# Weight prefetch pacing in stage 1, and the softmax-weight handoff with its transposes on TensorE in stage 3

A Trainium2 kernel in raw Bass, reviewed for correctness before it was run.

## The reference

~~~python
import numpy as np
import jax
import jax.numpy as jnp
def _softmax(x, axis=-1):
    return jax.nn.softmax(x, axis=axis)
def _gelu(x):
    return jax.nn.gelu(x, approximate=True)
def _silu(x):
    return jax.nn.silu(x)
def _sigmoid(x):
    return jax.nn.sigmoid(x)
def _layernorm(x, axis=-1, eps=1e-05):
    m = jnp.mean(x, axis=axis, keepdims=True)
    v = jnp.var(x, axis=axis, keepdims=True)
    return (x - m) / jnp.sqrt(v + eps)
def _scatter_add(tgt, idx, src, axis=0):
    return tgt.at[idx].add(src)
def _segment_sum(src, seg, n):
    return jax.ops.segment_sum(src, seg, n)
kernel_name = 'mk_rec_standalone_d1_rec_r8_c9d8d2'
def setup_inputs(seed: int=0):
    np.random.seed(seed)
    _w = jnp.asarray
    def _rec_inputs():
        import jax
        import jax.numpy as jnp
        _rk = jax.random.key(seed)
        r_x = -0.0002422 + 0.999987 * jax.random.normal(jax.random.fold_in(_rk, 1), (2048, 50, 32), jnp.float32)
        return r_x
    r_x = _rec_inputs()
    def _L0_rec_setup():
        import jax, jax.numpy as jnp
        import numpy as np
        B, N, D, T, HOPS = (2048, 50, 32, 2, 1)
        key = jax.random.key(seed)
        ks = jax.random.split(key, 12)
        s = 0.05
        return {'x': jax.random.normal(ks[0], (B, N, D), jnp.float32), 'masker_param': jax.random.normal(ks[1], (T, N * D, N * N), jnp.float32) * s, 'masker_bias': jax.random.normal(ks[2], (T, N * N), jnp.float32) * s, 'weight': jax.random.normal(ks[3], (HOPS, D, D), jnp.float32) * s, 'w_ih': jax.random.normal(ks[4], (3 * D, D), jnp.float32) * s, 'w_hh': jax.random.normal(ks[5], (3 * D, D), jnp.float32) * s, 'b_ih': jax.random.normal(ks[6], (3 * D,), jnp.float32) * s, 'b_hh': jax.random.normal(ks[7], (3 * D,), jnp.float32) * s, 'bn_gamma': jnp.ones((T * N * D,), jnp.float32), 'bn_beta': jnp.zeros((T * N * D,), jnp.float32), 'ln_gamma': jnp.ones((T, N, D), jnp.float32), 'ln_beta': jnp.zeros((T, N, D), jnp.float32), 'attn_w': jax.random.normal(ks[8], (1, D), jnp.float32) * s, 'attn_b': jax.random.normal(ks[9], (1,), jnp.float32) * s}
    _L0_rec_all = _L0_rec_setup()
    _L0_rec_in = {k: v for k, v in _L0_rec_all.items() if k in ('masker_param', 'masker_bias', 'weight', 'w_ih', 'w_hh', 'b_ih', 'b_hh', 'bn_gamma', 'bn_beta', 'ln_gamma', 'ln_beta', 'attn_w', 'attn_b')}
    del _L0_rec_all
    return {'r_x': r_x, 'L0_rec_masker_param': _L0_rec_in['masker_param'], 'L0_rec_masker_bias': _L0_rec_in['masker_bias'], 'L0_rec_weight': _L0_rec_in['weight'], 'L0_rec_w_ih': _L0_rec_in['w_ih'], 'L0_rec_w_hh': _L0_rec_in['w_hh'], 'L0_rec_b_ih': _L0_rec_in['b_ih'], 'L0_rec_b_hh': _L0_rec_in['b_hh'], 'L0_rec_bn_gamma': _L0_rec_in['bn_gamma'], 'L0_rec_bn_beta': _L0_rec_in['bn_beta'], 'L0_rec_ln_gamma': _L0_rec_in['ln_gamma'], 'L0_rec_ln_beta': _L0_rec_in['ln_beta'], 'L0_rec_attn_w': _L0_rec_in['attn_w'], 'L0_rec_attn_b': _L0_rec_in['attn_b']}
def reference(r_x, L0_rec_masker_param, L0_rec_masker_bias, L0_rec_weight, L0_rec_w_ih, L0_rec_w_hh, L0_rec_b_ih, L0_rec_b_hh, L0_rec_bn_gamma, L0_rec_bn_beta, L0_rec_ln_gamma, L0_rec_ln_beta, L0_rec_attn_w, L0_rec_attn_b):
    import jax
    import jax.numpy as jnp
    def _L0_rec_ref(x, masker_param, masker_bias, weight, w_ih, w_hh, b_ih, b_hh, bn_gamma, bn_beta, ln_gamma, ln_beta, attn_w, attn_b):
        import jax, jax.numpy as jnp
        import numpy as np
        B, N, D, T, HOPS = (2048, 50, 32, 2, 1)
        b, n, d = x.shape
        t = masker_param.shape[0]
        fusion = x.reshape(b, n * d)
        adj = jnp.einsum('bn,tnm->btm', fusion, masker_param) + masker_bias
        adj = jax.nn.relu(adj).reshape(b, t, n, n)
        adj = adj / (adj.sum(axis=-1, keepdims=True) + 1e-06)
        h = jnp.broadcast_to(x[:, None], (b, t, n, d))
        for i in range(weight.shape[0]):
            m = jnp.einsum('btnd,de->btne', h, weight[i])
            m = jnp.einsum('btnm,btmd->btnd', adj, m)
            gates = m @ w_ih.T + b_ih + h @ w_hh.T + b_hh
            r, z, ng = jnp.split(gates, 3, axis=-1)
            r = jax.nn.sigmoid(r)
            z = jax.nn.sigmoid(z)
            ng = jnp.tanh(r * ng)
            h = (1.0 - z) * ng + z * h
        xr = h.reshape(b, t * n * d)
        mu = xr.mean(axis=0)
        var = xr.var(axis=0)
        xr = (xr - mu) / jnp.sqrt(var + 1e-05) * bn_gamma + bn_beta
        h = xr.reshape(b, t, n, d)
        lmu = h.mean(axis=(1, 2, 3), keepdims=True)
        lvar = h.var(axis=(1, 2, 3), keepdims=True)
        h = (h - lmu) / jnp.sqrt(lvar + 1e-05) * ln_gamma + ln_beta
        scores = jnp.squeeze(h @ attn_w.T + attn_b, -1)
        w = jax.nn.softmax(scores, axis=-1)
        out = jnp.einsum('btn,btnd->btd', w, h)
        return out.reshape(b, t * d)
    y = _L0_rec_ref(r_x, L0_rec_masker_param, L0_rec_masker_bias, L0_rec_weight, L0_rec_w_ih, L0_rec_w_hh, L0_rec_b_ih, L0_rec_b_hh, L0_rec_bn_gamma, L0_rec_bn_beta, L0_rec_ln_gamma, L0_rec_ln_beta, L0_rec_attn_w, L0_rec_attn_b)
    return y
_drawn_inputs = setup_inputs
def setup_inputs(seed=0):
    import zlib
    import numpy as np
    out = dict(_drawn_inputs(seed))
    spreads = {'L0_rec_bn_gamma': (1.0, 0.2),
     'L0_rec_bn_beta': (0.0, 0.1),
     'L0_rec_ln_gamma': (1.0, 0.2),
     'L0_rec_ln_beta': (0.0, 0.1)}
    factors = {'L0_rec_masker_param': 4.958,
     'L0_rec_masker_bias': 8.0,
     'L0_rec_b_ih': 5.531,
     'L0_rec_b_hh': 5.806}
    for name, (base, spread) in spreads.items():
        noise = np.random.default_rng([zlib.crc32(name.encode()), seed]).standard_normal(out[name].shape)
        drawn = base * np.exp(spread * noise) if base else spread * noise
        out[name] = jnp.asarray(drawn.astype(out[name].dtype))
    for name, factor in factors.items():
        out[name] = (out[name] * factor).astype(out[name].dtype)
    return out
~~~

## The kernel before

This version passed the check below.

Parts that the change does not touch are left out, as marked.

~~~python
import concourse.bass as bass
from concourse import mybir
from contextlib import ExitStack
fp32 = mybir.dt.float32
fp32r = mybir.dt.float32r
ALU = mybir.AluOpType
ACT = mybir.ActivationFunctionType
AX = mybir.AxisListType
B, N, D, T = 2048, 50, 32, 2
TN = T * N
P = 128
TILES = B // P
KX = N * D
KF = KX // P
KR = KX - KF * P
assert 2 * KR == P
KC = KF + 1
BIAS_HI = KR + 32
KLAST = BIAS_HI + 1
GN = 10
GW = GN * N
GROUPS = T * N // GN
BLK = 8
BLOCKS = TILES // BLK
ITERS = BLOCKS * GROUPS
MPAD = 64
PAIRS = GN // 2
EPS_ROW = 1e-6
EPS = 1e-5
UNITS = [(u, min(u + 2, KC)) for u in range(0, KC, 2)]
NU = len(UNITS)
T_AT = 3
BANK = 512
QB = 4
ROUNDS = 32 // QB
RC = QB * TN
XPARTS = 4
XG = 32 // XPARTS
TPARTS = 4
TC = TN // TPARTS
LAST_V = 3 * TN // 5
R_G, Z_G, N_G = 0, 1, 2
FQ = P // D
FC = TN // FQ
F = TN * D
CB = 4
CW = CB * P
QC = (FC + 3) // 4
QR = FQ * QC
def wait(eng, sem, value):
    if not (isinstance(value, int) and value <= 0):
        eng.wait_ge(sem, value)
def stage1(nc, psum, xT, W, adjT, ident_d):
    with ExitStack() as ctx:
        sb = lambda name, shape, dt=fp32: ctx.enter_context(nc.sbuf_tensor(name, shape, dt))
        sem = lambda name: ctx.enter_context(nc.semaphore(name))
# ... lines 57 to 61 left out
        w_raw = sb("w_raw", [P, KC + 1, GW])
        ident = sb("ident_sb", [P, P])
        u = sb("u", [P, 2, GN, N])
        an = sb("an", [P, 2, PAIRS, 2, MPAD])
        rows = sb("rows", [P, 3, GN])
        at = sb("at", [P, 2, PAIRS, P])
        x_loaded, ident_loaded = sem("x_loaded"), sem("ident_loaded")
        w_loaded = [sem(f"w_loaded{i}") for i in range(NU)]
        x_hi_ready, x_ready = sem("x_hi_ready"), sem("x_ready")
        w_hi_ready, w_ready, w_used = sem("w_hi_ready"), sem("w_ready"), sem("w_used")
        mm_done, u_ready, an_ready = sem("mm_done"), sem("u_ready"), sem("an_ready")
        tr_done, at_ready = sem("tr_done"), sem("at_ready")
# ... lines 74 to 83 left out
        def _(sp):
            def load_x(bt):
                if bt >= 1:
                    sp.wait_ge(x_ready, bt)
                sp.dma_start(x_raw[:, 0:KC, :], xT_main[:, :, bt * P:(bt + 1) * P]).then_inc(x_loaded, 16)
                sp.dma_start(x_raw[0:KLAST, KC, :],
                             xT[KC * P:KC * P + KLAST, bt * P:(bt + 1) * P]).then_inc(x_loaded, 16)
            def load_w(i, group, after):
                k0, k1 = UNITS[i]
                if after is not None:
                    sp.wait_ge(w_ready, after)
                cols = bass.ds(group * GW, GW)
                sp.dma_start(w_raw[:, k0:k1, :], W_main[:, k0:k1, cols]).then_inc(w_loaded[i], 16)
                if i == NU - 1:
                    sp.dma_start(w_raw[0:KLAST, KC, :], W[KC * P:KC * P + KLAST, cols]).then_inc(w_loaded[i], 16)
            def store_tile(c, c2, tile, group):
                sp.wait_ge(at_ready, c + 1)
                for half in range(2):
                    sp.dma_start(adjT[tile, :, bass.ds(group * GN + half * PAIRS, PAIRS), :],
                                 at[MPAD * half:MPAD * half + N, c2, :, :]).then_inc(at_stored[c2], 16)
            load_x(0)
            for i in range(NU):
                load_w(i, 0, None)
                if i == 0:
                    sp.dma_start(ident[:, :], ident_d).then_inc(ident_loaded, 16)
            for blk in range(BLOCKS):
                for it, group in p1_iters(sp, blk):
                    for w in range(BLK):
                        if isinstance(it, int) and it == 0 and w + 1 < BLK:
                            load_x(w + 1)
                        if w == 1 and not (isinstance(it, int) and it == ITERS - 1):
                            nxt = 0 if isinstance(it, int) and it % GROUPS == GROUPS - 1 else group + 1
                            for i in range(NU):
                                load_w(i, nxt, it * NU + i + 1)
                        c = it * BLK + w
                        if w > 0:
                            store_tile(c - 1, (w - 1) % 2, blk * BLK + w - 1, group)
                        elif not (isinstance(it, int) and it == 0):
                            if isinstance(it, int) and it % GROUPS == 0:
                                store_tile(c - 1, 1, blk * BLK - 1, GROUPS - 1)
                            else:
                                store_tile(c - 1, 1, blk * BLK + BLK - 1, group - 1)
                        if isinstance(it, int) and it == GROUPS - 1 and blk + 1 < BLOCKS:
                            load_x(BLK + w)
            store_tile(ITERS * BLK - 1, 1, TILES - 1, GROUPS - 1)
            sp.wait_ge(at_stored[0], 32 * (ITERS * BLK // 2))
            sp.wait_ge(at_stored[1], 32 * (ITERS * BLK // 2))
        def split_x_hi(act, bt):
            act.wait_ge(x_loaded, 32 * (bt + 1))
            if bt >= BLK:
                act.wait_ge(mm_done, (GROUPS - 1) * BLK + bt - BLK + 1)
            cols = bass.ts(bt % BLK, P)
            nc.scalar.copy(x_hi[:, 0:KF, cols], x_raw[:, 0:KF, :])
            nc.scalar.copy(x_hi[0:KLAST, KF, cols], x_raw[0:KLAST, KC, :])
            nc.scalar.copy(x_lo[:, KF, cols], x_raw[:, KF, :]).then_inc(x_hi_ready, 1)
        def split_x_lo(dve, bt):
            dve.wait_ge(x_hi_ready, bt + 1)
            cols = bass.ts(bt % BLK, P)
            nc.vector.tensor_tensor(x_lo[:, 0:KF, cols], x_raw[:, 0:KF, :], x_hi[:, 0:KF, cols].bitcast(fp32), ALU.subtract)
            nc.vector.tensor_tensor(x_lo[KR:P, KF, cols], x_raw[KR:P, KF, :], x_lo[KR:P, KF, cols].bitcast(fp32),
                                    ALU.subtract).then_inc(x_ready, 1)
        def split_w_hi(act, i, it):
            act.wait_ge(w_loaded[i], (it + 1) * (32 if i == NU - 1 else 16))
            if not (isinstance(it, int) and it == 0):
                if i == NU - 1:
                    act.wait_ge(mm_done, it * BLK)
                else:
                    act.wait_ge(w_used, (it - 1) * (NU - 1) + i + 1)
            k0, k1 = UNITS[i]
            if i == NU - 1:
                nc.scalar.copy(w_lo[0:KLAST, KF, :], w_raw[0:KLAST, KC, :])
            nc.scalar.copy(w_hi[:, k0:k1, :], w_raw[:, k0:k1, :]).then_inc(w_hi_ready, 1)
        def split_w_lo(dve, i, it):
            dve.wait_ge(w_hi_ready, it * NU + i + 1)
            k0, k1 = UNITS[i]
            if i < NU - 1:
                nc.vector.tensor_tensor(w_lo[:, k0:k1, :], w_raw[:, k0:k1, :],
                                        w_hi[:, k0:k1, :].bitcast(fp32), ALU.subtract).then_inc(w_ready, 1)
            else:
                nc.vector.tensor_tensor(w_lo[0:BIAS_HI, KF, :], w_raw[0:BIAS_HI, KC, :],
                                        w_lo[0:BIAS_HI, KF, :].bitcast(fp32), ALU.subtract).then_inc(w_ready, 1)
        @block.scalar
        def _(act):
            def relu(c, c2, start=False):
                act.wait_ge(mm_done, c + 1)
                if not start:
                    act.wait_ge(an_ready, c - 1)
                nc.scalar.activation(u[:, c2].rearrange("p n m -> p (n m)"), mm_out(c2), ACT.Relu).then_inc(u_ready, 1)
# ... lines 172 to 243 left out
        def _(pe):
            def transposes(c, c2, start=False):
# ... lines 246 to 248 left out
                for q in range(PAIRS):
                    last = nc.tensor.transpose(tr_out(c2)[:, q * P:(q + 1) * P],
                                               an[:, c2, q].rearrange("p h m -> p (h m)"), ident[:, :])
                last.then_inc(tr_done, 1)
            def window(it, w, blk, c, start=False, bank_free=False, none_before=False):
                pe.wait_ge(x_ready, blk * BLK + w + 1)
# ... lines 255 to 257 left out
                for i, (k0, k1) in enumerate(UNITS):
                    if w == 0:
                        pe.wait_ge(w_ready, it * NU + i + 1)
                    for k in range(k0, k1):
                        if k < KF:
# ... lines 263 to 268 left out
                    if i == NU - 1:
                        last.then_inc(mm_done, 1)
                    elif w == BLK - 1:
                        last.then_inc(w_used, 1)
                    if none_before and i == NU - 1:
                        pe.wait_ge(ident_loaded, 16)
# ... lines 275 to 296 left out
def stage2(nc, psum, ins, adjT, hF, stats):
    with ExitStack() as ctx:
        sb = lambda name, shape, dt=fp32: ctx.enter_context(nc.sbuf_tensor(name, shape, dt))
        sem = lambda name: ctx.enter_context(nc.semaphore(name))
# ... lines 301 to 340 left out
        S = 2 * ROUNDS
# ... lines 342 to 350 left out
        def _(sp):
# ... lines 352 to 374 left out
            load_adj(0, 0)
            sp.dma_start(ident[:], ins["ident"]).then_inc(ident_loaded, 16)
            load_xg(1, 1)
            load_adj(1, 1)
# ... lines 379 to 385 left out
        def _(act):
# ... lines 387 to 389 left out
            def x_hi(it, r, k):
                if k == 0:
                    act.wait_ge(xg_loaded[r], (it + 1) * 16)
                    wait(act, gate_done[Z_G], it * S if r else it * S - ROUNDS)
                g = slice(k * XG, (k + 1) * XG)
                nc.scalar.copy(xg_hi[:, r, g], xg[:, r, g]).then_inc(xg_hi_ready, 1)
# ... lines 396 to 398 left out
            def evacuate(tile, n):
                act.wait_ge(turned, tile * len(batches) + n + 1)
                if n == 0:
                    wait(act, hC_stored, 16 * tile)
                c0, c1 = batches[n]
                nc.scalar.copy(hC[:, c0:c1, :].rearrange("p c b -> p (c b)"),
                               turn_bank[:, 0:(c1 - c0) * P]).then_inc(hC_ready, 1)
            def turn(it, more):
                for s in range(S):
# ... lines 408 to 410 left out
                    if s + 1 < S or more:
                        wait(act, gate_done[Z_G], it * S + s)
                        m_halves(it + (s + 1) // S, (s + 1) % S)
                    k = s % ROUNDS - (ROUNDS - 1 - XPARTS)
                    if 0 <= k < XPARTS and (s < ROUNDS or more):
                        x_hi(it + s // ROUNDS, 1 - s // ROUNDS, k)
                    act.wait_ge(gate_done[R_G], it * S + s + 1)
                    wait(act, h_ready, it * S + s - 1)
                    nc.scalar.activation(r_gate[:, s % 2], gate_bank(R_G, s), ACT.Sigmoid,
                                         bias=bias[:, R_G:R_G + 1]).then_inc(r_ready, 1)
# ... lines 421 to 435 left out
        def _(dve):
# ... lines 437 to 440 left out
            for j in range(4):
                q = slice(D * j, D * j + D)
                nc.vector.tensor_copy(wd[q, 0, :, q], psum[q, 0:3 * D].rearrange("p (g e) -> p g e", g=3))
                last = nc.vector.tensor_copy(wd[q, 1, :, q], whh4[q, :].rearrange("p (g e) -> p g e", g=3))
            last.then_inc(blocks_ready, 1)
            nc.vector.tensor_tensor(bias[:], biases[:, 0], biases[:, 1], ALU.add).then_inc(bias_ready, 1)
            dve.wait_ge(wd_hi_ready, 1)
# ... lines 448 to 478 left out
            def turn_rows(it, r, k):
                tile = it * 2 + r
                if k == 0:
                    dve.wait_ge(h_ready, (tile + 1) * ROUNDS)
                    wait(dve, turned, tile * len(batches))
                c = slice(k * TC, (k + 1) * TC)
                nc.vector.transpose(hT[:, c], hG[:, r, :, c].rearrange("p g c -> p c g")).then_inc(hT_ready, 1)
            def turn(it, more):
                for s in range(S):
# ... lines 488 to 493 left out
                    if s % ROUNDS == 0:
                        wait(dve, hG_free[s // ROUNDS], it)
                    finish(it, s)
                    r, q = divmod(s, ROUNDS)
# ... lines 498 to 513 left out
            by_node = h.rearrange("p g c -> p c g")
            nc.vector.tensor_reduce(means[:, TILES - 1, 0:LAST_V], by_node, AX.X, ALU.add).then_inc(last_step, 1)
            dve.wait_ge(last_step, 1)
            nc.vector.tensor_scalar(mean, mean, 1.0 / 32, None, ALU.mult).then_inc(last_step, 1)
            dve.wait_ge(last_step, 2)
            dve.wait_ge(hT_ready, TILES * TPARTS)
            nc.vector.tensor_tensor(h, h, mean.to_broadcast([P, 32, LAST_V]), ALU.subtract).then_inc(last_step, 1)
            dve.wait_ge(last_step, 3)
            nc.vector.tensor_tensor(h, h, h, ALU.mult).then_inc(last_step, 1)
            dve.wait_ge(last_step, 4)
            nc.vector.tensor_reduce(dev, by_node, AX.X, ALU.add)
        @block.gpsimd
        def _(pool):
            TT = nc.gpsimd.tensor_tensor
# ... lines 528 to 559 left out
        def _(pe):
            pe.wait_ge(consts_loaded, 64)
            nc.tensor.matmul(psum[:, 0:3 * D], wT4[:], wih[:], start=True, stop=True).then_inc(g_product, 1)
            pe.wait_ge(wd_ready, 1)
            def aggregate(s):
                r, q = divmod(s, ROUNDS)
                rows = slice(MPAD * r, MPAD * r + N)
                for gi in range(QB):
                    for j in range(4):
                        b = 32 * j + q * QB + gi
                        last = nc.tensor.matmul(ax_bank(s)[D * j:D * j + D, gi * TN:(gi + 1) * TN],
                                                xs[rows, b, :], adj[rows, :, b], start=True, stop=True)
                last.then_inc(ax_done, 1)
            def gates(it, s, more):
                r, q = divmod(s, ROUNDS)
# ... lines 575 to 582 left out
                for gate in (R_G, N_G, Z_G):
                    if gate == Z_G:
                        if q and (r or not (isinstance(it, int) and it == 0)):
                            turn_chunks(it * 2 + r - 1, q - 1)
                        wait(pe, z_ready, it * S + s)
                    else:
                        wait(pe, n_in_ready if gate == N_G else r_ready, it * S + s - 1)
                    terms = []
                    for part, (hi, lo) in enumerate(((m_hi[:, s % 2], m_lo[:, s % 2]), xb)):
                        terms += [(wd_lo[:, part, gate], hi), (wd_hi[:, part, gate], lo), (wd_hi[:, part, gate], hi)]
                    for i, (w, m) in enumerate(terms):
                        last = nc.tensor.matmul(gate_bank(gate, s), w, m, start=i == 0, stop=i == len(terms) - 1)
                    last.then_inc(gate_done[gate], 1)
            def turn_chunks(tile, n):
                c0, c1 = batches[n]
                pe.wait_ge(hT_ready, tile * TPARTS + (c1 * FQ + TC - 1) // TC)
                wait(pe, hC_ready, tile * len(batches) + n)
                features = hT[:].rearrange("p c d -> p (c d)")
                for c in range(c0, c1):
                    last = nc.tensor.transpose(turn_bank[:, (c - c0) * P:(c - c0 + 1) * P],
                                               features[:, c * P:(c + 1) * P], ident[:])
                last.then_inc(turned, 1)
            def turn(it, more):
                for s in range(S):
# ... lines 607 to 618 left out
def stage3(nc, psum, ins, hF, stats, out):
    with ExitStack() as ctx:
        sb = lambda name, shape, dt=fp32: ctx.enter_context(nc.sbuf_tensor(name, shape, dt))
        sem = lambda name: ctx.enter_context(nc.semaphore(name))
        means, devs = stats
        SW = 4 * QR
# ... lines 625 to 645 left out
        LA, ALA, CLA, LBA, ALG = (sb(n, [P, FC]) for n in ("LA_sb", "ALA_sb", "CLA_sb", "LBA_sb", "ALG_sb"))
# ... lines 647 to 651 left out
        K = sb("K_sb", [P, 3, SW])
# ... lines 653 to 656 left out
        qs = sb("qs", [P, CW])
        st = sb("row_stats", [P, 9, CB])
        sc = sb("sc3", [P, 3, CB, SW])
        mx = sb("mx3", [P, 3, CB, T])
        w = sb("w3", [P, 3, CB, TN])
        wT = sb("wT3", [TN, 3, CW])
        w_hi = sb("w_hi3", [TN, CW], fp32r)
        w_lo = sb("w_lo3", [TN, CW], fp32r)
        O_sb = sb("O_sb", [P, CW])
        res = sb("res3", [T * D, 2, CW])
        loaded, fold_loaded = sem("loaded3"), sem("fold_loaded")
        step_done, std_done, spread_ready = sem("step_done"), sem("std_done"), sem("spread_ready")
        folded, k_done, cols_ready = sem("folded"), sem("k_done"), sem("cols_ready")
        h_loaded = [[sem(f"h_loaded{p}{i}") for i in range(QC)] for p in range(2)]
        sq_ready, sq_used = sem("sq_ready"), sem("sq_used")
        qs_ready, qt_done, qt_read = sem("qs_ready"), sem("qt_done"), sem("qt_read")
        var_ready, rstd_ready, shifted, exp_ready, w_ready = (sem(n) for n in ("var_ready", "rstd_ready", "shifted", "exp_ready", "w3_ready"))
        row_step = sem("row_step")
        wT_done, wT_ready, w_lo_ready = sem("wT_done"), sem("wT_ready"), sem("w_lo_ready")
        wb_done, pr_ready, pr_used = sem("wb_done"), sem("pr_ready"), sem("pr_used")
        o_ready, res_done, res_ready = sem("o_ready"), sem("res_done"), sem("res_ready")
        stored = [sem("stored0"), sem("stored1")]
        bank = lambda b, cols=CW, rows=P: psum[0:rows, b * BANK:b * BANK + cols]
        q_bank, qt_bank, o_bank, res_bank = bank(0), bank(1), bank(5), bank(6, rows=T * D)
        wT_bank = lambda n: bank((2, 7)[n % 2], rows=TN)
        wb_bank = lambda n: bank(3 + n % 2)
        k_bank = psum[:, 7 * BANK:8 * BANK]
        NBLK = TILES // CB
        order = [j * QC + i for i in range(QC) for j in range(4) if j * QC + i < FC]
        half = FC // 2
        ahead = lambda i: (18 if i == 0 else 8) if i + 1 < NBLK else 0
        POOL_FIRST = 11
        block = ctx.enter_context(nc.Block())
        loads = [(ident[:], ins["ident"]), (quarter[:], ins["quarter"]),
                 (score_mask[:], ins["score_mask"]), (square_mask[:], ins["square_mask"]),
                 (pool_mask[:], ins["pool_mask"]), (spread_raw, ins["spread"]), (fold_out[:], ins["fold_out"]),
                 (par[:], ins["par"]), (aw[:], ins["aw"]), (ab[:], ins["attn_b"].partition_broadcast(P)),
                 (rowpar[:], ins["rowpar"]), (t_mask[:], ins["t_mask"])]
        @block.sync
        def _(sp):
            sp.dma_start(fold[:], ins["fold"]).then_inc(fold_loaded, 16)
            for dst, src in loads:
                sp.dma_start(dst, src).then_inc(loaded, 16)
            def load_h(i):
                p = i % 2
                for n in range(QC):
                    cs = slice(n, FC, QC)
                    if i >= 2:
                        sp.wait_ge(pr_ready, FC * (i - 2) + 1 + max(order.index(c) for c in range(n, FC, QC)))
                    for k in range(CB):
                        sp.dma_start(h[:, p, cs, k * P:(k + 1) * P], hF[i * CB + k, :, cs, :]).then_inc(h_loaded[p][n], 16)
            def store(sp, i):
                sp.wait_ge(res_ready, i + 1)
                sp.dma_start(out[:, i * CW:(i + 1) * CW], res[:, i % 2]).then_inc(stored[i % 2], 16)
            load_h(0)
            sp.wait_ge(spread_ready, 1)
            load_h(1)
            for i in range(2, NBLK):
                load_h(i)
                store(sp, i - 2)
            for i in (NBLK - 2, NBLK - 1):
                store(sp, i)
            for p in range(2):
                sp.wait_ge(stored[p], 16 * (NBLK // 2))
        @block.vector
        def _(dve):
# ... lines 723 to 727 left out
            V = nc.vector
            by_node = lambda ap: ap.rearrange("p i c -> p c i")
            step(V.memset(ones[:], 1.0))
            step(V.memset(eps[:], EPS))
# ... lines 732 to 780 left out
            dve.wait_ge(cols_ready, 2)
            def per_row(ap, width=SW):
                return ap.unsqueeze(2).to_broadcast([P, CB, width])
            m = [0]
            def rstep(ins_):
                m[0] += 1
                ins_.then_inc(row_step, 1)
            def last_step():
                dve.wait_ge(row_step, m[0])
            def softmax(i):
                dve.wait_ge(sq_used, FC * (i + 1))
                wait(dve, qt_done, i)
                V.tensor_copy(qs[:], q_bank).then_inc(qs_ready, 1)
                yield
# ... lines 795 to 807 left out
                yield
                last_step()
                rstep(V.tensor_tensor(dm2, dm, dm, ALU.mult))
                yield
                last_step()
                rstep(V.scalar_tensor_tensor(out=v0, in0=s2, scalar=1.0 / F, in1=dm2, op0=ALU.mult, op1=ALU.subtract))
                yield
                last_step()
                V.tensor_scalar(v1, v0, 0.0, None, ALU.max).then_inc(var_ready, 1)
                yield
                scores = lambda k: sc[:, k].rearrange("p s (j r) -> p s j r", j=4)
                V.tensor_tensor(scores(0), rows[:, :, :, 0:QR],
                                K[:, 2].rearrange("p (j r) -> p j r", j=4).unsqueeze(1).to_broadcast([P, CB, 4, QR]),
                                ALU.add).then_inc(qt_read, 1)
                yield
                rstep(V.tensor_tensor(sc[:, 1], K[:, 0:1].to_broadcast([P, CB, SW]), per_row(nm), ALU.mult))
                yield
                last_step()
                dve.wait_ge(qt_read, i + 1)
                rstep(V.tensor_tensor(sc[:, 0], sc[:, 0], sc[:, 1], ALU.add))
                yield
                last_step()
                dve.wait_ge(rstd_ready, i + 1)
                rstep(V.reciprocal(rs, std_))
                yield
                last_step()
                rstep(V.tensor_tensor(sc[:, 0], sc[:, 0], per_row(rs), ALU.mult))
                yield
                last_step()
                rstep(V.tensor_tensor(sc[:, 0], sc[:, 0], K[:, 1:2].to_broadcast([P, CB, SW]), ALU.add))
                yield
                last_step()
                nodes = lambda ap: ap.rearrange("p s (t n) -> p s t n", t=T)
                spread_t = lambda ap: ap.unsqueeze(3).to_broadcast([P, CB, T, N])
                live = nodes(sc[:, 0, :, 0:TN])
                rstep(V.tensor_reduce(mx[:, 0], live, AX.X, ALU.max))
                yield
                last_step()
                V.tensor_tensor(nodes(sc[:, 1, :, 0:TN]), live, spread_t(mx[:, 0]), ALU.subtract).then_inc(shifted, 1)
                yield
                dve.wait_ge(exp_ready, i + 1)
                ex = nodes(sc[:, 2, :, 0:TN])
                rstep(V.tensor_reduce(mx[:, 1], ex, AX.X, ALU.add))
                yield
                last_step()
                rstep(V.reciprocal(mx[:, 2], mx[:, 1]))
                yield
                last_step()
                rstep(V.tensor_tensor(nodes(w[:, 2]), ex, spread_t(mx[:, 2]), ALU.mult))
                yield
                last_step()
                rstep(V.tensor_tensor(w[:, 0], w[:, 2], per_row(rs, TN), ALU.mult))
                yield
                last_step()
                V.tensor_tensor(w[:, 1], w[:, 0], per_row(nm, TN), ALU.mult).then_inc(w_ready, 1)
            def pool(i):
                next_steps = softmax(i + 1) if i + 1 < NBLK else iter(())
                dve.wait_ge(wT_ready, 3 * i + 1)
                V.tensor_tensor(w_lo[:], wT[:, 0], w_hi[:].bitcast(fp32), ALU.subtract).then_inc(w_lo_ready, 1)
                for k, c in enumerate(order):
                    g = i * FC + k
                    dve.wait_ge(wb_done, g + 1)
                    wait(dve, pr_used, g - 2)
                    V.scalar_tensor_tensor(out=pr[:, g % 3], in0=h[:, i % 2, c, :], scalar=nmu[:, c:c + 1], in1=wb_bank(g),
                                           op0=ALU.add, op1=ALU.mult).then_inc(pr_ready, 1)
                    if k == 3 and i:
                        result(i - 1)
                    if k >= POOL_FIRST:
                        for _ in range(2):
                            next(next_steps, None)
                dve.wait_ge(pr_used, FC * (i + 1))
                V.tensor_copy(O_sb[:], o_bank).then_inc(o_ready, 1)
                for _ in next_steps:
                    pass
            def result(i):
                dve.wait_ge(res_done, i + 1)
                if i >= 2:
                    dve.wait_ge(stored[i % 2], 16 * (i // 2))
                V.tensor_copy(res[:, i % 2], res_bank).then_inc(res_ready, 1)
            for _ in softmax(0):
                pass
            for i in range(NBLK):
                pool(i)
            result(NBLK - 1)
        @block.scalar
        def _(act):
# ... lines 894 to 898 left out
            def square(i, k):
                g, c = i * FC + k, order[k]
                act.wait_ge(h_loaded[i % 2][c % QC], 16 * CB * (i // 2 + 1))
                wait(act, sq_used, g - 3)
                nc.scalar.activation(sq[:, g % 4], h[:, i % 2, c, :], ACT.Square, bias=Csq[:, c:c + 1],
                                     scale=A[:, c:c + 1]).then_inc(sq_ready, 1)
            def copy_weights(i):
                for k in range(3):
                    act.wait_ge(wT_done, 3 * i + k + 1)
                    if k == 0:
                        wait(act, wb_done, FC * i)
                        wait(act, w_lo_ready, i)
                        wait(act, res_done, i)
                        nc.scalar.copy(w_hi[:], wT_bank(3 * i))
                    nc.scalar.copy(wT[:, k], wT_bank(3 * i + k)).then_inc(wT_ready, 1)
            for k in range(FC):
                square(0, k)
            for i in range(NBLK):
                first = ahead(i)
                act.wait_ge(var_ready, i + 1)
                nc.scalar.activation(st[:, 7], st[:, 6], ACT.Sqrt, bias=eps[:]).then_inc(rstd_ready, 1)
# ... lines 920 to 925 left out
                copy_weights(i)
                if i + 1 < NBLK:
                    for k in range(first, FC):
                        square(i + 1, k)
        @block.tensor
        def _(pe):
            MM = nc.tensor.matmul
# ... lines 933 to 938 left out
            def k_row(k, src):
                for q in range(FQ):
                    MM(k_bank[:, k * SW + q:k * SW + q + FQ * (FC - 1) + 1:FQ], quarter[:, q], src[:], start=True, stop=True)
            MM(k_bank[:, 3 * SW:3 * SW + 1], ones[:], sums[:, 0:1], start=True, stop=True).then_inc(k_done, 1)
            pe.wait_ge(step_done, ST_CSQ)
            k_row(0, LA)
            k_row(1, LBA)
            k_row(2, CLA)
            MM(k_bank[:, 3 * SW + 1:3 * SW + 2], ones[:], sums[:, 1:2], start=True, stop=True).then_inc(k_done, 1)
            pe.wait_ge(cols_ready, 1)
            def sums_of(i, k):
                g, c = i * FC + k, order[k]
                j = c // QC
                out_ = q_bank[D * j:D * j + D, :]
                if k == 0:
                    wait(pe, qs_ready, i)
                pe.wait_ge(h_loaded[i % 2][c % QC], 16 * CB * (i // 2 + 1))
                MM(out_, score_cols[:, c], h[:, i % 2, c, :], start=c % QC == 0, stop=False)
                pe.wait_ge(sq_ready, g + 1)
                last = MM(out_, square_mask[:], sq[:, g % 4], start=False, stop=c % QC == QC - 1 or c == FC - 1)
                last.then_inc(sq_used, 1)
            def turn_sums(i):
                pe.wait_ge(qs_ready, i + 1)
                wait(pe, qt_read, i)
                for s in range(CB):
                    last = nc.tensor.transpose(qt_bank[:, s * P:(s + 1) * P], qs[:, s * P:(s + 1) * P], ident[:])
                last.then_inc(qt_done, 1)
            def turn_weights(i):
                pe.wait_ge(w_ready, i + 1)
                for k in range(3):
                    wait(pe, wT_ready, 3 * i + k - 1)
                    for s in range(CB):
                        last = nc.tensor.transpose(wT_bank(3 * i + k)[:, s * P:(s + 1) * P], w[:, k, s], ident[:])
                    last.then_inc(wT_done, 1)
            def spread_weights(i, k):
                g, c = i * FC + k, order[k]
                wait(pe, pr_ready, g - 1)
                MM(wb_bank(g), spread[:, c], w_lo[:], start=True, stop=False)
                MM(wb_bank(g), spread[:, c], w_hi[:], start=False, stop=True).then_inc(wb_done, 1)
            def pool_chunk(i, k):
                g, c = i * FC + k, order[k]
                pe.wait_ge(pr_ready, g + 1)
                if k == 0:
                    wait(pe, o_ready, i)
                parts = [(0, c), (1, FC)] if c == half else [(int(c > half), c)]
                for t, col in parts:
                    j = 2 * t + c % 2
                    in_group = [x for x in order if x % 2 == c % 2 and (x <= half if t == 0 else x >= half)]
                    last = MM(o_bank[D * j:D * j + D, :], pool_cols[:, col], pr[:, g % 3],
                              start=c == in_group[0], stop=c == in_group[-1])
                last.then_inc(pr_used, 1)
            def finish(i):
                last = None
                pe.wait_ge(o_ready, i + 1)
                pe.wait_ge(wT_ready, 3 * i + 3)
                wait(pe, res_ready, i)
                MM(res_bank, fold_out[:], O_sb[:], start=True, stop=False)
                for k in range(3):
                    last = MM(res_bank, rowblk[:, k].rearrange("p t d -> p (t d)"), wT[:, k], start=False, stop=k == 2)
                last.then_inc(res_done, 1)
            for k in range(FC):
                sums_of(0, k)
            turn_sums(0)
            for i in range(NBLK):
                left = list(range(FC)) if i + 1 < NBLK else []
                while left and left[0] < ahead(i):
                    sums_of(i + 1, left.pop(0))
                if i == 0:
                    pe.wait_ge(cols_ready, 2)
                turn_weights(i)
                pe.wait_ge(w_lo_ready, i + 1)
                for k in range(FC):
                    spread_weights(i, k)
                    for _ in range(2):
                        if left:
                            sums_of(i + 1, left.pop(0))
                    if k >= 2:
                        pool_chunk(i, k - 2)
                    if k == POOL_FIRST and i + 1 < NBLK:
                        assert not left
                        turn_sums(i + 1)
                pool_chunk(i, FC - 2)
                pool_chunk(i, FC - 1)
                finish(i)
ST_MEAN = 5
ST_VAR = ST_MEAN + 5
ST_LA = ST_VAR + 3
ST_VARF = ST_LA + 2 * FQ
ST_CSQ = ST_VARF + 9
def program(nc, ins, out):
    adjT = nc.dram_tensor("adjT", [TILES, N, TN, P], fp32, kind="Internal").ap()
    hF = nc.dram_tensor("hF", [TILES, P, FC, P], fp32, kind="Internal").ap()
    with nc.psum_tensor("psum", [P, 8 * BANK], fp32) as psum:
        stage1(nc, psum, ins["xT"], ins["W"], adjT, ins["ident"])
        with nc.sbuf_tensor("means", [P, TILES, TN], fp32) as means, nc.sbuf_tensor("devs", [P, TILES, TN], fp32) as devs:
            stage2(nc, psum, ins, adjT, hF, (means, devs))
            stage3(nc, psum, ins, hF, (means, devs), out)
def masks(np, dtype):
    q, d = np.divmod(np.arange(P), D)
    c, r, tn = np.arange(FC), np.arange(D), np.arange(TN)
    masker = (FQ * c[None, :] + q[:, None]) // N
# ... lines 1040 to 1053 left out
def kernel(r_x, L0_rec_masker_param, L0_rec_masker_bias, L0_rec_weight, L0_rec_w_ih, L0_rec_w_hh, L0_rec_b_ih, L0_rec_b_hh,
# ... lines 1055 to 1058 left out
    x = np.asarray(r_x)
    to = lambda a: np.asarray(a)
    gates = np.stack([to(L0_rec_b_ih).reshape(3, D), to(L0_rec_b_hh).reshape(3, D)]).transpose(2, 0, 1)
    def chunks(a, below):
        rest, zeros = a[KF * P:], np.zeros((BIAS_HI - KR - 1, a.shape[1]), a.dtype)
        return np.concatenate([a[:KF * P], rest, rest, rest, below, zeros, below])
    arrays = {
# ... lines 1066 to 1069 left out
        "fold": np.tile(np.eye(D, dtype=x.dtype), (4, 4)),
        "xm": x.transpose(1, 0, 2),
        "xg": x.reshape(TILES, 4, 32, N, D).transpose(0, 1, 4, 2, 3).reshape(TILES, P, 32, N),
        "wT4": np.tile(to(L0_rec_weight)[0].T, (1, 4)),
        "wihT": to(L0_rec_w_ih).T,
        "whhT4": np.tile(to(L0_rec_w_hh).T, (4, 1)),
        "biases": np.tile(gates, (4, 1, 1)),
# ... lines 1077 to 1079 left out
        "aw": np.tile(to(L0_rec_attn_w).reshape(D, 1), (FQ, 1)),
# ... lines 1081 to 1085 left out
    ins = {name: nc.dram_tensor(name, a.shape, mybir.dt.from_np(a.dtype), kind="ExternalInput").ap() for name, a in arrays.items()}
    out = nc.dram_tensor("out", [T * D, B], fp32, kind="ExternalOutput").ap()
# ... lines 1088 to 1091 left out
~~~

## The change

The change shortens two start-up delays. In stage 1 the first iteration spreads its seven weight prefetches over windows 1 to 6, so that they no longer queue ahead of the x loads and tile stores. In stage 3 `w_ready` now counts twice per block, so TensorE can transpose `w[:, 0]` before `w[:, 1]` is ready. The other two transposes move into the first two chunks of the pooling loop, and the lead of the next block's sums drops from 8 chunks to 4.

~~~diff
--- before.py
+++ after.py
@@ -110,12 +110,13 @@
                 for it, group in p1_iters(sp, blk):
                     for w in range(BLK):
                         if isinstance(it, int) and it == 0 and w + 1 < BLK:
                             load_x(w + 1)
-                        if w == 1 and not (isinstance(it, int) and it == ITERS - 1):
+                        if not (isinstance(it, int) and it == ITERS - 1):
                             nxt = 0 if isinstance(it, int) and it % GROUPS == GROUPS - 1 else group + 1
                             for i in range(NU):
-                                load_w(i, nxt, it * NU + i + 1)
+                                if w == (min(i + 1, BLK - 2) if isinstance(it, int) and it == 0 else 1):
+                                    load_w(i, nxt, it * NU + i + 1)
                         c = it * BLK + w
                         if w > 0:
                             store_tile(c - 1, (w - 1) % 2, blk * BLK + w - 1, group)
                         elif not (isinstance(it, int) and it == 0):
@@ -683,9 +684,9 @@
         k_bank = psum[:, 7 * BANK:8 * BANK]
         NBLK = TILES // CB
         order = [j * QC + i for i in range(QC) for j in range(4) if j * QC + i < FC]
         half = FC // 2
-        ahead = lambda i: (18 if i == 0 else 8) if i + 1 < NBLK else 0
+        ahead = lambda i: (18 if i == 0 else 4) if i + 1 < NBLK else 0
         POOL_FIRST = 11
         block = ctx.enter_context(nc.Block())
         loads = [(ident[:], ins["ident"]), (quarter[:], ins["quarter"]),
                  (score_mask[:], ins["score_mask"]), (square_mask[:], ins["square_mask"]),
@@ -855,11 +856,11 @@
                 last_step()
                 rstep(V.tensor_tensor(nodes(w[:, 2]), ex, spread_t(mx[:, 2]), ALU.mult))
                 yield
                 last_step()
-                rstep(V.tensor_tensor(w[:, 0], w[:, 2], per_row(rs, TN), ALU.mult))
-                yield
-                last_step()
+                V.tensor_tensor(w[:, 0], w[:, 2], per_row(rs, TN), ALU.mult).then_inc(w_ready, 1)
+                yield
+                dve.wait_ge(w_ready, 2 * i + 1)
                 V.tensor_tensor(w[:, 1], w[:, 0], per_row(nm, TN), ALU.mult).then_inc(w_ready, 1)
             def pool(i):
                 next_steps = softmax(i + 1) if i + 1 < NBLK else iter(())
                 dve.wait_ge(wT_ready, 3 * i + 1)
@@ -962,15 +963,14 @@
                 wait(pe, qt_read, i)
                 for s in range(CB):
                     last = nc.tensor.transpose(qt_bank[:, s * P:(s + 1) * P], qs[:, s * P:(s + 1) * P], ident[:])
                 last.then_inc(qt_done, 1)
-            def turn_weights(i):
-                pe.wait_ge(w_ready, i + 1)
-                for k in range(3):
-                    wait(pe, wT_ready, 3 * i + k - 1)
-                    for s in range(CB):
-                        last = nc.tensor.transpose(wT_bank(3 * i + k)[:, s * P:(s + 1) * P], w[:, k, s], ident[:])
-                    last.then_inc(wT_done, 1)
+            def turn_weights(i, k):
+                pe.wait_ge(w_ready, 2 * i + (1 if k == 0 else 2))
+                wait(pe, wT_ready, 3 * i + k - 1)
+                for s in range(CB):
+                    last = nc.tensor.transpose(wT_bank(3 * i + k)[:, s * P:(s + 1) * P], w[:, k, s], ident[:])
+                last.then_inc(wT_done, 1)
             def spread_weights(i, k):
                 g, c = i * FC + k, order[k]
                 wait(pe, pr_ready, g - 1)
                 MM(wb_bank(g), spread[:, c], w_lo[:], start=True, stop=False)
@@ -1004,12 +1004,14 @@
                 while left and left[0] < ahead(i):
                     sums_of(i + 1, left.pop(0))
                 if i == 0:
                     pe.wait_ge(cols_ready, 2)
-                turn_weights(i)
+                turn_weights(i, 0)
                 pe.wait_ge(w_lo_ready, i + 1)
                 for k in range(FC):
                     spread_weights(i, k)
+                    if k < 2:
+                        turn_weights(i, k + 1)
                     for _ in range(2):
                         if left:
                             sums_of(i + 1, left.pop(0))
                     if k >= 2:
~~~

## The check

The check is the build for the chip, then a run in the instruction-level simulator with its race detector on. The run must end, and the outputs must be finite and agree with the reference within bounds. The ways it can end:

A. it passes
B. a data race: two accesses to the same memory (SBUF, PSUM or DRAM) that nothing orders, a PSUM bank conflict among them
C. a semaphore race: a wait that different increments can meet, or an increment or clear that is not ordered with a wait and can change what the wait sees
D. deadlock or hang: instructions wait on each other for ever, whether the build finds the cycle, the simulator stops, or the run times out
E. NaN or inf turns up in an output or on the way
F. wrong values: finite, but they differ from the reference by more than the check allows
G. a read of memory that was never written or still holds another tile's data, or an access out of bounds
H. the build refuses the kernel: no space, an operand or instruction that the hardware rules do not allow, or a check of the builder such as low-precision accumulation
I. the chip stops the program with an error

## The review, before the run

**Constants.** FC = 25, QC = 7, NU = 7, BLK = 8, NBLK = 4, POOL_FIRST = 11.

**Stage 3, order of TensorE against ScalarE (least trusted).** `turn_weights(i, 1)` and `turn_weights(i, 2)` now sit inside the k loop, with `sums_of` calls between them. Block 0 has `ahead(0)` = 18.

- TensorE runs `sums_of(1, 0..17)`, `turn_weights(0, 0)`, the wait on `w_lo_ready`, `spread_weights(0, 0)` and `turn_weights(0, 1)`. `wT_done` is then 2.
- Still at k = 0 it enters `sums_of(1, 18)`. There g = 43, so `pe.wait_ge(sq_ready, g + 1)` needs 44.
- `sq_ready` rises only in `square`. Block 0 gives 25. The final loop `for k in range(first, FC)` starts at 18 and stands after `copy_weights(i)`. Squares 0 to 17 of block 1 must therefore come earlier, in the elided lines, and give 43.
- ScalarE is inside `copy_weights(0)`. Copies 0 and 1 pass. Copy 2 executes `act.wait_ge(wT_done, 3 * i + k + 1)`, which needs 3.
- The third `wT_done` comes from `turn_weights(0, 2)`, which TensorE issues at k = 1, behind the blocked `sums_of(1, 18)`.

TensorE therefore waits for square 18, ScalarE must finish copy 2 before that square, and copy 2 waits for TensorE. VectorE then stops at k = 1 waiting for `wb_done` 2.

The Trainium skill's "TensorE: Matmul & The Clock Gate" says matmuls stay in program order and ScalarE is strict FIFO, so neither engine can step around its wait. The previous version issued all three transposes before any sum at or beyond `first`, so it had no such cycle. With `ahead` = 4 the same cycle exists for i = 1 and 2 at square 4.

The one escape is that the six elided ScalarE lines run squares beyond `ahead(i)` and raise `first`. The four-slot `sq` ring would allow up to four extra squares, and two would carry TensorE through k = 0. Nothing shown does this.

**`w_ready` counts: safe.** Each softmax adds two, so the values after block i are 2i+1 and 2i+2. TensorE waits for 2i+1 at k = 0 and 2i+2 otherwise. VectorE waits for `2 * i + 1` before reading `w[:, 0]`. Dropping one `rstep` also drops `m[0]` by one, so `last_step` stays consistent.

**Reuse of `w`: safe.** `softmax(i + 1)` steps start at k = 11, after VectorE has waited for that chunk's `wb_done`. That matmul follows all three transposes in TensorE order.

**`wT_bank`, banks 2 and 7: safe.** `wait(pe, wT_ready, 3 * i + k - 1)` still guarantees that the copy two transposes back is done. `cols_ready` 2 still guards bank 7 against `k_bank`.

**`wT`, `w_hi`, `w_lo`: safe.** The waits on `wb_done`, `w_lo_ready` and `res_done` in `copy_weights` are unchanged. `finish` still waits for `wT_ready` 3i+3.

**`assert not left`: holds.** With `ahead` = 4, 21 sums remain. Two per k are gone by k = 10, before the test at k = 11.

**Stage 1 loads: safe as far as shown.** In iteration 0, units 0 to 6 load at windows 1, 2, 3, 4, 5, 6, 6, each exactly once. Other iterations keep window 1.

- Each load still waits for `it * NU + i + 1` on `w_ready`, so `w_raw` is overwritten only after both splits have read it.
- The totals on `w_loaded` are unchanged: 16 per unit, 32 for the last.
- The last loads sit behind `store_tile(4)`, which needs `at_ready` 5. The next weight split needs window 7's matmuls, or all of iteration 0 for the last unit. Tile 4 should be transposed by then, though that part is elided.

**Numerics and shapes.** Operands and arithmetic are unchanged.

Chances: A 8, B 2, C 2, D 85, E 0.5, F 1, G 0.5, H 0.5, I 0.5.
Forecast: D.

## The result

The version deadlocked.

~~~text
DeadlockException: Deadlock detected!
simulate(): machine quiescent with 24 timeline(s) still parked — deadlock:
  core 0 I-7462: parked on SemWait { wait: SyncWait { sync_type: semaphore, id: 195, ant_name: Some("pr_ready"), wait_mode: sem_ge_imm, wait_value: Some(4), wait_reg: None }, receive_overhead_ns: 0 }
  core 0 I-7679: parked on SemWait { wait: SyncWait { sync_type: semaphore, id: 194, ant_name: Some("wb_done"), wait_mode: sem_ge_imm, wait_value: Some(2), wait_reg: None }, receive_overhead_ns: 7 }
  core 0 I-7681: parked on DeviceAcquire { device: Engine { engine: DVE, component: WAIT_STAGE }, role: OTHER, parts: DeviceParts { mask: 65535, mode: 0 } }
  core 0 I-7683: parked on DeviceAcquire { device: Engine { engine: DVE, component: WAIT_STAGE }, role: OTHER, parts: DeviceParts { mask: 65535, mode: 0 } }
  core 0 I-8268: parked on SemWait { wait: SyncWait { sync_type: semaphore, id: 191, ant_name: Some("wT_done"), wait_mode: sem_ge_imm, wait_value: Some(3), wait_reg: None }, receive_overhead_ns: 8 }
  core 0 I-8270: parked on DeviceAcquire { device: Engine { engine: Activation, component: WAIT_STAGE }, role: OTHER, parts: DeviceParts { mask: 65535, mode: 0 } }
  core 0 I-8701: parked on DeviceAcquire { device: Engine { engine: PE, component: WAIT_STAGE }, role: OTHER, parts: DeviceParts { mask: 65535, mode: 0 } }
  core 0 I-8701: parked on SemWait { wait: SyncWait { sync_type: semaphore, id: 180, ant_name: Some("sq_ready"), wait_mode: sem_ge_imm, wait_value: Some(44), wait_reg: None }, receive_overhead_ns: 29 }
  core 0 I-8703: parked on DeviceAcquire { device: Engine { engine: PE, component: WAIT_STAGE }, role: OTHER, parts: DeviceParts { mask: 65535, mode: 0 } }
  core 0 I-8705: parked on DeviceAcquire { device: Engine { engine: PE, component: WAIT_STAGE }, role: OTHER, parts: DeviceParts { mask: 65535, mode: 0 } }
  core 0 I-8706: parked on DeviceAcquire { device: Engine { engine: PE, component: WAIT_STAGE }, role: OTHER, parts: DeviceParts { mask: 65535, mode: 0 } }
  core 0 I-8707: parked on DeviceAcquire { device: Engine { engine: PE, component: WAIT_STAGE }, role: OTHER, parts: DeviceParts { mask: 65535, mode: 0 } }
  core 0 I-8709: parked on DeviceAcquire { device: Engine { engine: PE, component: WAIT_STAGE }, role: OTHER, parts: DeviceParts { mask: 65535, mode: 0 } }
  core 0 I-9552: parked on SemWait { wait: SyncWait { sync_type: semaphore, id: 96, ant_name: Some("barrier_Pool_Activation_PE_DVE_SP_gather"), wait_mode: sem_ge_imm, wait_value: Some(4), wait_reg: None }, receive_overhead_ns: 8 }
  Core 0: PE waits for ACT, ACT waits for PE.
[cut]
~~~

## The repair

A later version passed the same check. Against the failing version:

~~~diff
--- before.py
+++ after.py
@@ -1003,20 +1003,21 @@
                 left = list(range(FC)) if i + 1 < NBLK else []
                 while left and left[0] < ahead(i):
                     sums_of(i + 1, left.pop(0))
                 if i == 0:
                     pe.wait_ge(cols_ready, 2)
                 turn_weights(i, 0)
                 pe.wait_ge(w_lo_ready, i + 1)
                 for k in range(FC):
                     spread_weights(i, k)
-                    if k < 2:
-                        turn_weights(i, k + 1)
+                    if k == 0:
+                        turn_weights(i, 1)
+                        turn_weights(i, 2)
                     for _ in range(2):
                         if left:
                             sums_of(i + 1, left.pop(0))
                     if k >= 2:
                         pool_chunk(i, k - 2)
                     if k == POOL_FIRST and i + 1 < NBLK:
                         assert not left
                         turn_sums(i + 1)
                 pool_chunk(i, FC - 2)
~~~

## Why

**Code order.** All numbers are for block i = 0, with FC = 25 and `ahead(0)` = 18.

- TensorE runs `sums_of(1, 0)` to `sums_of(1, 17)`, `turn_weights(0, 0)`, the wait on `w_lo_ready` and `spread_weights(0, 0)`. At k = 0 it then runs `turn_weights(0, 1)`, `sums_of(1, 18)` and `sums_of(1, 19)`. At k = 1 it runs `spread_weights(0, 1)` and `turn_weights(0, 2)`.
- ScalarE runs the elided lines and then `copy_weights(0)`, with copies 0, 1 and 2. After that comes `for k in range(first, FC):`, which issues the remaining squares of block 1.

**The fault.** These lines put the third weight transpose one chunk later than the second:

`if k < 2:`
`turn_weights(i, k + 1)`

The loop that calls `sums_of(i + 1, left.pop(0))` stands between the two calls.

**The cycle.** `sums_of(1, 18)` has g = 25 + 18 = 43, so `pe.wait_ge(sq_ready, g + 1)` asks for 44. That is the value printed for I-8701. Sums 0 to 17 had passed, so `sq_ready` was at least 43. The parked wait shows it was below 44, so it was exactly 43. The elided ScalarE lines had therefore supplied 18 squares of block 1 and no more.

Square 18 stands behind copy 2 on ScalarE. Copy 2 waits at `act.wait_ge(wT_done, 3 * i + k + 1)` for 3, the value printed for I-8268. `wT_done` was 2, because only `turn_weights(0, 0)` and `turn_weights(0, 1)` had run. The third increment belongs to `turn_weights(0, 2)`, behind the blocked sum on TensorE.

The tool says the same: "Core 0: PE waits for ACT, ACT waits for PE."

**The other parked waits follow.**

- `wb_done` 2 is VectorE in `pool(0)` at k = 1, waiting for `spread_weights(0, 1)`.
- `pr_ready` 4 fits the sync engine in `load_h(2)` at n = 0. The chunks 0, 7, 14 and 21 have indices 0 to 3 in `order`, which gives 0 + 1 + 3.

**The repair.** At `if k == 0:` it calls `turn_weights(i, 1)` and `turn_weights(i, 2)` together, before any further sum. All three `wT_done` increments then precede the first sum that needs a square from behind `copy_weights(i)`. ScalarE can finish copy 2 and reach square 18.

The extra call adds no new cycle. `turn_weights(i, 2)` waits for `wT_ready` 3i + 1. That is already met, because `w_lo_ready` i + 1 comes only after VectorE has waited for the same count.

This is a cure: it removes the cycle and loosens no wait. The early start after the first transpose is kept.

**Lines with no part in it.** The repair leaves the paced `load_w`, the doubled `w_ready` count and `ahead` = 4 as they are, and that version passed. The value 18 for block 0 is older than the change.

**Not settled.** Lines 920 to 925 are elided; only their yield of 18 squares in block 0 can be inferred. The same cycle at square 4 for i = 1 and 2 is expected if those blocks supply only `ahead(i)` squares, but this is not run, since the run stopped in block 0. Part of the tool's list is cut.

## On a chip

The kernel would hang on a chip too, since the cycle is in the semaphore waits and the order of two instruction streams. This rests on the code and on the Trainium skill's "Debugging Trainium Hangs", which gives an unsatisfiable set of semaphore waits as a cause of kernel hangs. No chip run is shown.

## The review in hindsight

The forecast was right and the cause was the one found. The deciding step was to write down TensorE's order after the split and put a number on the next wait: `sums_of(1, 18)` needs `sq_ready` 44 while the third `wT_done` stands behind it. Setting that beside ScalarE's order, with copy 2 ahead of the later squares, closed the cycle before any run.

The review also named the one thing that could have broken the argument, extra squares in the elided ScalarE lines. The printed wait for 44, with sums 0 to 17 already passed, rules that out for block 0. It also predicted VectorE's stop at `wb_done` 2.

It left one stage 1 point open, that tile 4 should be transposed in time. The run reached stage 3, so that pacing did not hang. No real flaw is visible.

## What to carry to other kernels

When a group of instructions on one engine is split and other work is put between the parts, list every wait inside that other work and find where its producer stands on the other engine. If that producer comes after a wait for the part that was moved back, the two engines deadlock, although every total of increments still matches its waits. Compute the semaphore values at the first trip: here 43 against 44 and 2 against 3 were enough. A transpose or copy that another engine needs before it can go on should be issued before any wait on that engine's later output.
